# A change to a kernel

A Trainium2 kernel in Tile for eight cores. Each change is traced through the code before it is run; then its result is given, and at the end why.

## The inputs

From the reference program:

~~~python
kernel_name = 'mk_seq_preln_d1_jaxref_r8_008e20'
~~~

The reference program's inputs, by name, type and shape, before any split over the cores:

~~~text
L0_attn_x: bfloat16 [32, 256, 128]
L0_attn_W_in: bfloat16 [512, 128]
L0_attn_conv_w: bfloat16 [256, 1, 4]
L0_attn_conv_b: bfloat16 [256]
L0_attn_W_gate: bfloat16 [96, 256]
L0_attn_W_delta: bfloat16 [256, 64]
L0_attn_delta_bias: bfloat16 [256]
L0_attn_A_log: bfloat16 [256, 16]
L0_attn_D: bfloat16 [256]
L0_attn_W_out: bfloat16 [128, 256]
L0_ffn_gate_w: bfloat16 [8, 128]
L0_ffn_w_gate: bfloat16 [8, 128, 176]
L0_ffn_w_up: bfloat16 [8, 128, 176]
L0_ffn_w_down: bfloat16 [8, 176, 128]
L0_ffn_sw_gate: bfloat16 [128, 352]
L0_ffn_sw_up: bfloat16 [128, 352]
L0_ffn_sw_down: bfloat16 [352, 128]
~~~

## The kernel

This version passes the check below. Lines that stand in the diff are not repeated here, as marked.

~~~python
import numpy as np
import ml_dtypes
import concourse.bass as bass
from concourse import mybir
from concourse.kernels.custom_comms.mesh import tile_mesh_allgather_device
ALU = mybir.AluOpType
AF = mybir.ActivationFunctionType
BF = mybir.dt.bfloat16
F32 = mybir.dt.float32
AX = mybir.AxisListType.X
CORES = ("core_a", "core_b", "hbm")
GROUPS = [list(range(8))]
H2 = 2
NG = 2
S = 16
E = 8
FE = 176
NF = E * FE
NSH = 352
def input_shard_spec():
    return {"L0_attn_x": (CORES, None, None)}
def kernel(tc, ins, outs):
    nc = tc.nc
    out = outs[0][:, :, :]
    V, G, A, PE, SP = nc.vector, nc.gpsimd, nc.scalar, nc.tensor, nc.sync
    I = {k[3:]: v[(slice(None),) * len(v.shape)] for k, v in ins.items()}
    x_d = I["attn_x"]
    cst = np.zeros((128, 192), np.float32)
    cst[:, :128] = np.eye(128)
    cst[:, 128:] = np.tile(np.eye(64), (2, 1))
    cst_d = nc.inline_tensor(cst.astype(ml_dtypes.bfloat16), name="cst")
    with (
        tc.tile_pool(name="w", bufs=1) as wp,
        tc.tile_pool(name="act", bufs=1) as ap,
# ... lines 35 to 114 stand in the diff
            for b in range(nb):
                V.bn_stats(out=st[:, b, :], in_=src[:, b, :])
            for b in range(nb):
                V.bn_aggr(out=mv[:, b, :], in_=st[:, b, :])
            ve = rp.tile([128, nb], F32, name="ve")
            V.tensor_scalar(out=ve[:], in0=mv[:, :, 1], scalar1=1e-5, scalar2=None, op0=ALU.add)
            rs = rp.tile([128, nb], F32, name="rs")
            G.tensor_tensor(out=rs[:], in0=ve[:], in1=npow[:, :nb], op=ALU.pow)
            return mv, rs
        def normalise(dst, src, mv, rs, nb, eng):
            if eng is A:
                nm = rp.tile([128, nb], F32, name="nm")
                V.scalar_tensor_tensor(out=nm[:], in0=mv[:, :, 0], scalar=-1.0, in1=rs[:], op0=ALU.mult, op1=ALU.mult)
            for b in range(nb):
                if eng is A:
                    A.activation(dst[:, b, :], src[:, b, :], AF.Identity, scale=rs[:, b:b + 1], bias=nm[:, b:b + 1])
# ... lines 131 to 175 stand in the diff
        xrT = wp.tile([128, 4, 2, 128], BF, name="xrT")
        segs = []
        nsplit = 0
        for j in range(11):
            e0 = (128 * j) // FE
            e1 = (128 * j + 127) // FE
            if e0 == e1:
                segs.append([(e0, None)])
            else:
                segs.append([(e0, nsplit), (e1, nsplit + 1)])
                nsplit += 2
        wuz = wp.tile([128, nsplit, 128], BF, name="wuz")
        def prep_late():
            gs = wp.tile([8, 1], F32, name="gs")
            V.tensor_reduce(out=gs[:], in_=gw_[:], axis=AX, op=ALU.add)
            V.tensor_scalar(out=gs[:], in0=gs[:], scalar1=1.0 / 128, scalar2=None, op0=ALU.mult)
            gf = wp.tile([8, 128], F32, name="gf")
            V.tensor_scalar(out=gf[:], in0=gw_[:], scalar1=gs[:], scalar2=None, op0=ALU.subtract)
            gh = wp.tile([8, 2, 128], BF, name="gh")
            V.tensor_copy(out=gh[:, 0, :], in_=gf[:])
            V.tensor_tensor(out=gh[:, 1, :], in0=gf[:], in1=gh[:, 0, :], op=ALU.subtract)
            pt = mm_bank("pt1", BF, 1024)
            for a in range(2):
                PE.transpose(pt[:, a * 128:(a + 1) * 128], wo_[:, a * 128:(a + 1) * 128], ident)
            for i in range(2):
                PE.transpose(pt[:, 256 + 8 * i:264 + 8 * i], gh[:, i, :], ident[:8, :8])
            V.tensor_copy(out=wout[:], in_=pt[:, :256].rearrange("p (a h) -> p a h", a=2))
            V.tensor_copy(out=gwc[:], in_=pt[:, 256:272].rearrange("p (i e) -> p i e", i=2))
            pw = mm_bank("pw")
            for a in range(2):
                for i in range(2):
                    PE.matmul(pw[:, a * 8:a * 8 + 8], wo_[:, a * 128:(a + 1) * 128], gwc[:, i, :], start=(i == 0), stop=(i == 1))
            for a in range(2):
                V.tensor_copy(out=wog[:, a, 0, :], in_=pw[:, a * 8:a * 8 + 8])
                V.tensor_tensor(out=wog[:, a, 1, :], in0=pw[:, a * 8:a * 8 + 8], in1=wog[:, a, 0, :], op=ALU.subtract)
# ... lines 211 to 217 stand in the diff
                for e, z in segs[j]:
                    if z is not None:
# ... lines 220 to 330 stand in the diff
            g, q = divmod(n, 2)
            xb = px.tile([128, 2, 256], F32, name="xb", tag="x")
            for b in range(4):
                PE.matmul(xb[:].rearrange("p s (t b) -> p s b t", b=4)[:, :, b, :], duT[g][64 * q:64 * q + 64, b, a, :],
                          dgb[g][64 * q:64 * q + 64, b, 2 * sp:2 * sp + 2, :], start=True, stop=True)
            xbs[k] = xb
# ... lines 337 to 361 stand in the diff
                g, q = divmod(n, 2)
# ... lines 363 to 375 stand in the diff
                    for a in range(2):
# ... lines 377 to 408 stand in the diff
            V.tensor_reduce(out=zz[:, 0, :], in_=ex[:], axis=AX, op=ALU.add)
            V.tensor_reduce(out=zz[:, 1, :], in_=em[:], axis=AX, op=ALU.add)
            den = rp.tile([128, 2], F32, name="den")
            V.scalar_tensor_tensor(out=den[:], in0=zz[:, 0, :], scalar=1e-20, in1=zz[:, 1, :], op0=ALU.mult, op1=ALU.add)
            rd = rp.tile([128, 2], F32, name="rd")
            V.reciprocal(out=rd[:], in_=den[:])
            cm = rp.tile([128, 2, 8], BF, name="cm")
# ... lines 416 to 434 stand in the diff
                    o = pu[:, i * 256:(i + 1) * 256]
                    if j >= 11:
                        PE.matmul(o, wu[:, j * 128:(j + 1) * 128], xT[:], start=True, stop=True)
                    else:
# ... lines 439 to 448 stand in the diff
                        for c in range(2):
                            PE.matmul(pcb[:, (2 * i + c) * 128:(2 * i + c + 1) * 128],
# ... lines 451 to 492 stand in the diff
            SP.dma_start(out=out.rearrange("(r n) (t c) d -> n t r (c d)", n=4, c=2)[n], in_=every[:])
        def run(gen):
            for _ in gen:
# ... lines 496 to 533 stand in the diff
                    except StopIteration:
                        side.remove(gen)
            for gen in side:
                run(gen)
            run(stage_c(3, True))
~~~

## The check

Each version is built for the chip and then run in the instruction-level simulator with its race detector on. The run must end, and the outputs must be finite and agree with the reference within bounds. A version can fail by a data race, a semaphore race, a deadlock, NaN or inf, wrong values, a read of memory that it has not written, or a refusal by the build. The simulator fills memory that was never written with NaN and refuses most reads of bytes that still belong to an earlier tile. Tile gives a tile its slot at its first write; tiles of one tag take their slots in the order in which the code first writes them, while other ready work may be reordered; a deadlock over slots is found when the kernel is built.

## Change 1, to the kernel above

~~~diff
--- before.py
+++ after.py
@@ -35,80 +35,74 @@
         tc.tile_pool(name="rot", bufs=2) as rp,
         tc.tile_pool(name="dr", bufs=1, space=bass.MemoryType.DRAM) as dp,
         tc.tile_pool(name="psx", bufs=2, space=bass.MemoryType.PSUM) as px,
-        tc.tile_pool(name="psm", bufs=4, space=bass.MemoryType.PSUM) as pm,
-        tc.tile_pool(name="psy", bufs=2, space=bass.MemoryType.PSUM) as py,
+        tc.tile_pool(name="psm", bufs=3, space=bass.MemoryType.PSUM) as pm,
+        tc.tile_pool(name="psy", bufs=1, space=bass.MemoryType.PSUM) as py,
     ):
         def mm_bank(name, dt=F32, cols=512):
             return pm.tile([128, cols], dt, name=name, tag="mm")
         xt = [wp.tile([128, 4, 128], BF, name=f"x{g}") for g in range(NG)]
-        def load_x(g):
-            for q in range(2):
-                SP.dma_start(out=xt[g][64 * q:64 * q + 64].rearrange("p b d -> p (b d)"),
-                             in_=x_d[2 * g + q].rearrange("(t b) d -> t (b d)", b=4))
-        load_x(0)
+        xgd = x_d.rearrange("n (t b) d -> (n t) (b d)", b=4)
         cs = wp.tile([128, 192], BF, name="cs")
-        A.dma_start(out=cs[:], in_=cst_d[:, :])
         ident = cs[:, :128]
         win = wp.tile([128, 4, 128], BF, name="win")
-        A.dma_start(out=win[:], in_=I["attn_W_in"].rearrange("(a p) d -> p a d", p=128))
         cw = wp.tile([128, 2, 4], BF, name="cw")
+        wg_ = wp.tile([96, 256], BF, name="wgate")
+        wd_ = wp.tile([128, 2, 64], BF, name="wdelta")
+        cols = wp.tile([128, 3, 2], BF, name="cols")
+        alog = wp.tile([128, 2, S], BF, name="alog")
+        SP.dma_start(out=xt[0][:].rearrange("p b d -> p (b d)"), in_=xgd[:128])
+        A.dma_start(out=cs[:], in_=cst_d[:, :])
+        SP.dma_start(out=win[:], in_=I["attn_W_in"].rearrange("(a p) d -> p a d", p=128))
         A.dma_start(out=cw[:], in_=I["attn_conv_w"].rearrange("(a p) o k -> p a (o k)", p=128))
-        wg_ = wp.tile([96, 256], BF, name="wgate")
+        SP.dma_start(out=xt[1][:].rearrange("p b d -> p (b d)"), in_=xgd[128:])
+        A.dma_start(out=cols[:, 0], in_=I["attn_conv_b"].rearrange("(a p) -> p a", p=128))
         SP.dma_start(out=wg_[:], in_=I["attn_W_gate"])
-        wd_ = wp.tile([128, 2, 64], BF, name="wdelta")
         SP.dma_start(out=wd_[:], in_=I["attn_W_delta"].rearrange("(a p) r -> p a r", p=128))
-        rows = wp.tile([1, 2, 256], BF, name="rows")
-        SP.dma_start(out=rows[:, 0, :], in_=I["attn_conv_b"].unsqueeze(0))
-        SP.dma_start(out=rows[:, 1, :], in_=I["attn_delta_bias"].unsqueeze(0))
-        alog = wp.tile([128, 2, S], BF, name="alog")
-        A.dma_start(out=alog[:], in_=I["attn_A_log"].rearrange("(a p) s -> p a s", p=128))
-        dsk = wp.tile([128, 2], BF, name="dsk")
-        A.dma_start(out=dsk[:], in_=I["attn_D"].rearrange("(a p) -> p a", p=128))
-        load_x(1)
+        SP.dma_start(out=cols[:, 1], in_=I["attn_delta_bias"].rearrange("(a p) -> p a", p=128))
+        SP.dma_start(out=alog[:], in_=I["attn_A_log"].rearrange("(a p) s -> p a s", p=128))
+        SP.dma_start(out=cols[:, 2], in_=I["attn_D"].rearrange("(a p) -> p a", p=128))
         wo_ = wp.tile([128, 256], BF, name="wout")
-        SP.dma_start(out=wo_[:], in_=I["attn_W_out"])
         gw_ = wp.tile([8, 128], BF, name="gw")
-        SP.dma_start(out=gw_[:], in_=I["ffn_gate_w"])
-        xr = []
-        for n in range(4):
-            t = wp.tile([128, 2, 128], BF, name=f"xr{n}")
-            SP.dma_start(out=t[:].rearrange("p c d -> p (c d)"), in_=x_d[n].rearrange("(t c) d -> t (c d)", c=2))
-            xr.append(t)
+        xr = wp.tile([128, 4, 2, 128], BF, name="xr")
         wg = wp.tile([128, 14 * 128], BF, name="wg")
         wu = wp.tile([128, 14 * 128], BF, name="wu")
         wdn = wp.tile([128, 14, 128], BF, name="wdn")
-        G.memset(wg[:, NF + NSH:], 0.0)
-        G.memset(wu[:, NF + NSH:], 0.0)
-        G.memset(wdn[96:, 13, :], 0.0)
-        SP.dma_start(out=wg[:, :NF].rearrange("d (e f) -> d e f", e=E),
-                     in_=I["ffn_w_gate"].rearrange("e d f -> d e f"))
-        SP.dma_start(out=wg[:, NF:NF + NSH], in_=I["ffn_sw_gate"])
-        SP.dma_start(out=wu[:, :NF].rearrange("d (e f) -> d e f", e=E),
-                     in_=I["ffn_w_up"].rearrange("e d f -> d e f"))
-        SP.dma_start(out=wu[:, NF:NF + NSH], in_=I["ffn_sw_up"])
-        SP.dma_start(out=wdn[:, :11, :], in_=I["ffn_w_down"].rearrange("e f d -> (e f) d")
-                     .rearrange("(j p) d -> p j d", p=128))
-        SP.dma_start(out=wdn[:, 11:13, :], in_=I["ffn_sw_down"][:256].rearrange("(j p) d -> p j d", p=128))
-        SP.dma_start(out=wdn[:96, 13, :], in_=I["ffn_sw_down"][256:])
+        def load_late():
+            SP.dma_start(out=wo_[:], in_=I["attn_W_out"])
+            SP.dma_start(out=gw_[:], in_=I["ffn_gate_w"])
+            SP.dma_start(out=xr[:].rearrange("p n c d -> p n (c d)"), in_=x_d.rearrange("n (t c) d -> t n (c d)", c=2))
+            SP.dma_start(out=wu[:, :NF].rearrange("d (e f) -> d e f", e=E),
+                         in_=I["ffn_w_up"].rearrange("e d f -> d e f"))
+            SP.dma_start(out=wu[:, NF:NF + NSH], in_=I["ffn_sw_up"])
+            SP.dma_start(out=wg[:, :NF].rearrange("d (e f) -> d e f", e=E),
+                         in_=I["ffn_w_gate"].rearrange("e d f -> d e f"))
+            SP.dma_start(out=wg[:, NF:NF + NSH], in_=I["ffn_sw_gate"])
+            SP.dma_start(out=wdn[:, :11, :], in_=I["ffn_w_down"].rearrange("e f d -> (e f) d")
+                         .rearrange("(j p) d -> p j d", p=128))
+            SP.dma_start(out=wdn[:, 11:13, :], in_=I["ffn_sw_down"][:256].rearrange("(j p) d -> p j d", p=128))
+            SP.dma_start(out=wdn[:96, 13, :], in_=I["ffn_sw_down"][256:])
         xnT = [ap.tile([128, 2, 259], BF, name=f"xnT{g}") for g in range(NG)]
-        u = [ap.tile([128, 2, 512], BF, name=f"u{g}") for g in range(NG)]
+        u = [ap.tile([128, 2, 2, 256], BF, name=f"u{g}") for g in range(NG)]
         so = [ap.tile([128, 2, 2, 256], BF, name=f"so{g}") for g in range(NG)]
-        dl = [ap.tile([128, 2, 512], BF, name=f"dl{g}") for g in range(NG)]
-        du = [ap.tile([128, 2, 512], BF, name=f"du{g}") for g in range(NG)]
+        dl = [ap.tile([128, 2, 2, 256], BF, name=f"dl{g}") for g in range(NG)]
+        du = [ap.tile([128, 2, 2, 256], BF, name=f"du{g}") for g in range(NG)]
         duT = [ap.tile([128, 4, 2, 128], BF, name=f"duT{g}") for g in range(NG)]
         dgb = [ap.tile([128, 4, S, 64], BF, name=f"dgb{g}") for g in range(NG)]
         cbc = [ap.tile([128, 2, S, 256], BF, name=f"cbc{g}") for g in range(NG)]
         yg = [ap.tile([128, 2, 256], BF, name=f"yg{n}") for n in range(4)]
-        for g in range(NG):
-            G.memset(xnT[g][:, :, 0:3], 0.0)
-        ones = wp.tile([1, 512], BF, name="ones")
-        V.memset(ones[:], 1.0)
+        NR = 5
+        fring = [ap.tile([128, 2, 2, 256], BF, name=f"fr{i}") for i in range(NR)]
+        f1 = [ap.tile([128, 2, 2, 256], BF, name=f"f1_{i}") for i in range(16)]
+        bT = [ap.tile([128, 4, S], BF, name=f"bT{g}") for g in range(NG)]
         npow = wp.tile([128, 4], F32, name="npow")
-        V.memset(npow[:], -0.5)
-        def nat(ap_):
-            return ap_.rearrange("p (b q t) -> p q b t", b=4, q=2)
-        def tim(ap_):
-            return ap_.rearrange("p q (t b) -> p q b t", b=4)
+        ebase = wp.tile([128, 32], F32, name="ebase")
+        colf = wp.tile([128, 3, 2], F32, name="colf")
+        wint = wp.tile([128, 4, 256], BF, name="wint")
+        wot = wp.tile([128, 2, 128], BF, name="wot")
+        wbc = wp.tile([128, 2, 32], BF, name="wbc")
+        wz = wp.tile([128, 2, 256], BF, name="wz")
+        nega = wp.tile([128, 2, S], F32, name="nega")
+        ddiag = wp.tile([128, 2, 128], BF, name="ddiag")
         def ln_stats(src, nb):
             st = rp.tile([128, nb, 6], F32, name="st")
             mv = rp.tile([128, nb, 2], F32, name="mv")
@@ -131,45 +125,6 @@
                 else:
                     V.tensor_scalar(out=dst[:, b, :], in0=src[:, b, :], scalar1=mv[:, b, 0:1], scalar2=rs[:, b:b + 1],
                                     op0=ALU.subtract, op1=ALU.mult)
-        wint = wp.tile([128, 4, 256], BF, name="wint")
-        wot = wp.tile([128, 2, 128], BF, name="wot")
-        wbc = wp.tile([128, 2, 32], BF, name="wbc")
-        wz = wp.tile([128, 2, 256], BF, name="wz")
-        nega = wp.tile([128, 2, S], F32, name="nega")
-        ddiag = wp.tile([128, 2, 128], BF, name="ddiag")
-        def prep_in():
-            cwf = wp.tile([128, 2, 4], F32, name="cwf")
-            V.tensor_copy(out=cwf[:], in_=cw[:])
-            for a in range(2):
-                ps = mm_bank("ps_wint")
-                dg = rp.tile([128, 4, 128], BF, name="dgk")
-                for k in range(4):
-                    V.tensor_scalar(out=dg[:, k, :], in0=ident, scalar1=cwf[:, a, k:k + 1], scalar2=None, op0=ALU.mult)
-                PE.matmul(ps[:], win[:, a, :], dg[:].rearrange("p k h -> p (k h)"), start=True, stop=True)
-                A.copy(wint[:, :, a * 128:(a + 1) * 128], ps[:].rearrange("p (k h) -> p k h", k=4))
-        def prep_gate():
-            pt2 = mm_bank("pt2", BF, 1024)
-            for a in range(2):
-                PE.transpose(pt2[:64, a * 128:(a + 1) * 128], wd_[:, a, :], ident)
-            for a in range(2):
-                PE.transpose(pt2[:, 256 + a * 96:256 + a * 96 + 96], wg_[:, a * 128:(a + 1) * 128], ident[:96, :96])
-            for a in range(2):
-                PE.transpose(pt2[:, 512 + a * 128:512 + (a + 1) * 128], win[:, 2 + a, :], ident)
-            wdt = wp.tile([64, 256], BF, name="wdt")
-            V.tensor_copy(out=wdt[:], in_=pt2[:64, :256])
-            V.tensor_copy(out=wbc[:], in_=pt2[:, 256:448].rearrange("p (a h) -> p a h", a=2)[:, :, 64:96])
-            V.tensor_copy(out=wot[:], in_=pt2[:, 512:768].rearrange("p (a h) -> p a h", a=2))
-            psd = mm_bank("psd")
-            for a in range(2):
-                PE.matmul(psd[:, a * 256:(a + 1) * 256], wg_[:64, a * 128:(a + 1) * 128], wdt[:], start=True, stop=True)
-            A.copy(wz[:], psd[:].rearrange("p (a h) -> p a h", a=2))
-            A.activation(nega[:], alog[:], AF.Exp)
-            V.tensor_scalar(out=nega[:], in0=nega[:], scalar1=-1.0, scalar2=None, op0=ALU.mult)
-        def prep_d():
-            dskf = wp.tile([128, 2], F32, name="dskf")
-            V.tensor_copy(out=dskf[:], in_=dsk[:])
-            for a in range(2):
-                V.tensor_scalar(out=ddiag[:, a, :], in0=ident, scalar1=dskf[:, a:a + 1], scalar2=None, op0=ALU.mult)
         wout = wp.tile([128, 2, 128], BF, name="woutT")
         gwc = wp.tile([128, 2, 8], BF, name="gwc")
         wog = wp.tile([128, 2, 2, 8], BF, name="wog")
@@ -211,7 +166,7 @@
             px_ = mm_bank("pxr", BF, 1024)
             for n in range(4):
                 for c in range(2):
-                    PE.transpose(px_[:, (2 * n + c) * 128:(2 * n + c + 1) * 128], xr[n][:, c, :], ident)
+                    PE.transpose(px_[:, (2 * n + c) * 128:(2 * n + c + 1) * 128], xr[:, n, c, :], ident)
             A.copy(xrT[:].rearrange("p n c t -> p (n c t)"), px_[:])
             G.memset(wuz[:], 0.0)
             for j in range(11):
@@ -220,111 +175,182 @@
                         lo = max(128 * j, e * FE)
                         hi = min(128 * j + 128, (e + 1) * FE)
                         G.tensor_copy(out=wuz[:, z, lo - 128 * j:hi - 128 * j], in_=wu[:, lo:hi])
-        def spread_b(eng, g, bT, s0, s1):
+        def spread_b(eng, g, s0, s1):
             n = s1 - s0
             for b in range(4):
                 eng.tensor_tensor(out=dgb[g][:, b, s0:s1],
                                   in0=cs[:, 128:].unsqueeze(1).broadcast_to([128, n, 64]),
-                                  in1=bT[:, b, s0:s1].unsqueeze(2).broadcast_to([128, n, 64]), op=ALU.mult)
-        def stage_a(g, hook=None):
-            mv, rs = ln_stats(xt[g], 4)
-            yield
-            if hook:
-                hook[0]()
-            xn = rp.tile([128, 4, 128], BF, name="xn")
-            normalise(xn, xt[g], mv, rs, 4, V)
-            yield
+                                  in1=bT[g][:, b, s0:s1].unsqueeze(2).broadcast_to([128, n, 64]), op=ALU.mult)
+        def quarter(t, b):
+            return t.rearrange("p q (t b) -> p b (q t)", b=4)[:, b, :]
+        def warm(n):
+            for _ in range(n):
+                PE.matmul(wps[0][:], zero[:, :128], zero[:], start=True, stop=True)
+        zero = wp.tile([128, 512], BF, name="zero")
+        wps = []
+        def input_stage():
+            V.memset(zero[:], 0.0)
+            V.memset(npow[:], -0.5)
+            dmy = rp.tile([128, 1], F32, name="dmy")
+            A.activation(dmy[:], zero[:, 0:1], AF.Silu)
+            wps.append(mm_bank("warm"))
+            warm(8)
+            G.memset(xnT[0][:, :, 0:3], 0.0)
+            G.memset(xnT[1][:, :, 0:3], 0.0)
+            G.memset(ebase[:], float(np.e))
+            cwf = rp.tile([128, 2, 4], F32, name="cwf")
+            mv0, rs0 = ln_stats(xt[0], 4)
+            V.tensor_copy(out=cwf[:], in_=cw[:])
+            dg = []
+            for a in range(2):
+                d_ = rp.tile([128, 4, 128], BF, name="dgk")
+                dg.append(d_)
+            for k in range(4):
+                V.tensor_scalar(out=dg[0][:, k, :], in0=ident, scalar1=cwf[:, 0, k:k + 1], scalar2=None, op0=ALU.mult)
+            G.tensor_copy(out=colf[:, 0], in_=cols[:, 0])
+            ps0 = mm_bank("ps_wint")
+            PE.matmul(ps0[:], win[:, 0, :], dg[0][:].rearrange("p k h -> p (k h)"), start=True, stop=True)
+            A.copy(wint[:, :, 0:128], ps0[:].rearrange("p (k h) -> p k h", k=4))
+            xn0 = rp.tile([128, 4, 128], BF, name="xn")
+            normalise(xn0, xt[0], mv0, rs0, 4, V)
+            pt2 = mm_bank("pt2", BF, 1024)
+            for a in range(2):
+                PE.transpose(pt2[:, 512 + a * 128:512 + (a + 1) * 128], win[:, 2 + a, :], ident)
             tp = mm_bank("tpx", BF, 1024)
             for b in range(4):
-                PE.transpose(tp[:, b * 128:(b + 1) * 128], xn[:, b, :], ident)
-            A.copy(tim(xnT[g][:, :, 3:]), nat(tp[:, :512]))
-            if hook:
-                hook[1]()
-            yield
-            pus = []
-            for a in range(2):
+                PE.transpose(tp[:, b * 128:(b + 1) * 128], xn0[:, b, :], ident)
+            A.copy(xnT[0][:, :, 3:].rearrange("p q (t b) -> p q b t", b=4),
+                   tp[:, :512].rearrange("p (b q t) -> p q b t", b=4, q=2))
+            for k in range(4):
+                V.tensor_scalar(out=dg[1][:, k, :], in0=ident, scalar1=cwf[:, 1, k:k + 1], scalar2=None, op0=ALU.mult)
+            ps1 = mm_bank("ps_wint")
+            PE.matmul(ps1[:], win[:, 1, :], dg[1][:].rearrange("p k h -> p (k h)"), start=True, stop=True)
+            V.tensor_copy(out=wint[:, :, 128:256], in_=ps1[:].rearrange("p (k h) -> p k h", k=4))
+            def conv(g, a):
                 pu = mm_bank("pu")
                 for k in range(4):
                     PE.matmul(pu[:], wint[:, k, a * 128:(a + 1) * 128], xnT[g][:, :, k:k + 256],
-                              start=(k == 0), stop=False)
-                PE.matmul(pu[:], rows[:, 0, a * 128:(a + 1) * 128], ones[:], start=False, stop=True)
-                pus.append(pu)
-                if g == 0:
-                    A.activation(nat(u[g][:, a]), tim(pu[:].rearrange("p (q t) -> p q t", q=2)), AF.Silu)
+                              start=(k == 0), stop=(k == 3))
+                A.activation(u[g][:, a].rearrange("p q t -> p (q t)"), pu[:], AF.Silu, bias=colf[:, 0, a:a + 1])
+            conv(0, 0)
+            for a in range(2):
+                PE.transpose(pt2[:64, a * 128:(a + 1) * 128], wd_[:, a, :], ident)
+            for a in range(2):
+                PE.transpose(pt2[:, 256 + a * 96:256 + a * 96 + 96], wg_[:, a * 128:(a + 1) * 128], ident[:96, :96])
+            wdt = wp.tile([64, 256], BF, name="wdt")
+            V.tensor_copy(out=wdt[:], in_=pt2[:64, :256])
+            V.tensor_copy(out=wbc[:], in_=pt2[:, 256:448].rearrange("p (a h) -> p a h", a=2)[:, :, 64:96])
+            V.tensor_copy(out=wot[:], in_=pt2[:, 512:768].rearrange("p (a h) -> p a h", a=2))
+            conv(0, 1)
+            psd = mm_bank("psd")
+            for a in range(2):
+                PE.matmul(psd[:, a * 256:(a + 1) * 256], wg_[:64, a * 128:(a + 1) * 128], wdt[:], start=True, stop=True)
+            V.tensor_copy(out=wz[:], in_=psd[:].rearrange("p (a h) -> p a h", a=2))
+            G.tensor_copy(out=colf[:, 1:], in_=cols[:, 1:])
+            alf = rp.tile([128, 2, S], F32, name="alf")
+            G.tensor_copy(out=alf[:], in_=alog[:])
+            G.tensor_tensor(out=alf[:].rearrange("p a s -> p (a s)"), in0=ebase[:], in1=alf[:].rearrange("p a s -> p (a s)"), op=ALU.pow)
+            G.tensor_scalar(out=nega[:], in0=alf[:], scalar1=-1.0, scalar2=0.0, op0=ALU.mult, op1=ALU.add)
+            mv1, rs1 = ln_stats(xt[1], 4)
+            pzs = {}
+            def delta(g):
+                for m in range(2):
+                    pz = px.tile([128, 512], F32, name="pz", tag="x")
+                    for a in range(2):
+                        PE.matmul(pz[:], wz[:, a, m * 128:(m + 1) * 128], u[g][:, a].rearrange("p q t -> p (q t)"),
+                                  start=(a == 0), stop=(a == 1))
+                    pzs[g, m] = pz
+            def bc(g):
+                pb = mm_bank("pb")
+                for b in range(4):
+                    for a in range(2):
+                        PE.matmul(pb[:, b * S:(b + 1) * S], quarter(u[g][:, a], b), wbc[:, a, :16],
+                                  start=(a == 0), stop=(a == 1))
+                V.tensor_copy(out=bT[g][:], in_=pb[:, :64].rearrange("p (b s) -> p b s", b=4))
+                pc = mm_bank("pc")
+                for a in range(2):
+                    PE.matmul(pc[:S, :], wbc[:, a, 16:32], u[g][:, a].rearrange("p q t -> p (q t)"), start=(a == 0), stop=(a == 1))
+                csb = rp.tile([S, 2, 256], BF, name="csb")
+                V.tensor_copy(out=csb[:], in_=pc[:S, :].rearrange("p (q t) -> p q t", q=2))
+                cdr = dp.tile([2, S, 256], BF, name=f"cdr{g}")
+                SP.dma_start(out=cdr[:, :, :].rearrange("q s t -> s q t"), in_=csb[:])
+                for i in range(4):
+                    for q in range(2):
+                        SP.dma_start(out=cbc[g][:, q, 4 * i:4 * i + 4],
+                                     in_=cdr[q, 4 * i:4 * i + 4].unsqueeze(0).broadcast_to([128, 4, 256]))
+            def outgate(g):
+                for a in range(2):
+                    po = mm_bank("po")
+                    PE.matmul(po[:], wot[:, a, :], xnT[g][:, :, 3:], start=True, stop=True)
+                    A.activation(so[g][:, a].rearrange("p q t -> p (q t)"), po[:], AF.Silu)
+            delta(0)
+            outgate(0)
+            bc(0)
+            xn1 = rp.tile([128, 4, 128], BF, name="xn")
+            normalise(xn1, xt[1], mv1, rs1, 4, V)
+            for b in range(4):
+                PE.transpose(tp[:, 512 + b * 128:512 + (b + 1) * 128], xn1[:, b, :], ident)
+            A.copy(xnT[1][:, :, 3:].rearrange("p q (t b) -> p q b t", b=4),
+                   tp[:, 512:].rearrange("p (b q t) -> p q b t", b=4, q=2))
+            conv(1, 0)
+            conv(1, 1)
+            outgate(1)
+            spread_b(V, 0, 0, 4)
+            spread_b(G, 0, 8, 12)
+            spread_b(G, 0, 12, 16)
+            def softplus(g):
+                for m in range(2):
+                    A.activation(dl[g][:, m].rearrange("p q t -> p (q t)"), pzs[g, m][:], AF.Softplus, bias=colf[:, 1, m:m + 1])
+            softplus(0)
+            delta(1)
+            bc(1)
+            softplus(1)
+            for m in range(2):
+                V.tensor_tensor(out=du[0][:, m], in0=dl[0][:, m], in1=u[0][:, m], op=ALU.mult)
+            spread_b(V, 0, 4, 8)
+            transpose_du(0)
+            for i in range(NR):
+                G.memset(fring[i][:, :, :, 0:1], 0.0)
+            for i in range(16):
+                G.memset(f1[i][:, :, :, 0:1], 0.0)
+            for a in range(2):
+                V.tensor_scalar(out=ddiag[:, a, :], in0=ident, scalar1=colf[:, 2, a:a + 1], scalar2=None, op0=ALU.mult)
+        def transpose_du(g):
+            for a in range(2):
+                td = mm_bank("td", BF, 1024)
+                for b in range(4):
+                    PE.transpose(td[:, b * 128:(b + 1) * 128], quarter(du[g][:, a], b), ident)
+                V.tensor_copy(out=duT[g][:, :, a, :], in_=td[:, :512].rearrange("p (b h) -> p b h", b=4))
+        def fill():
+            for m in range(2):
+                V.tensor_tensor(out=du[1][:, m], in0=dl[1][:, m], in1=u[1][:, m], op=ALU.mult)
+                yield
+            for s0 in range(0, 16, 2):
+                spread_b(V if s0 % 4 == 0 else G, 1, s0, s0 + 2)
+                yield
+            transpose_du(1)
             yield
-            pos = []
-            for a in range(2):
-                po = mm_bank("po")
-                PE.matmul(po[:], wot[:, a, :], xnT[g][:, :, 3:], start=True, stop=True)
-                pos.append(po)
-            while g == 1 and ready["burst"] is False:
-                yield
-            for a in range(2):
-                if g == 1:
-                    A.activation(nat(u[g][:, a]), tim(pus[a][:].rearrange("p (q t) -> p q t", q=2)), AF.Silu)
-            for a in range(2):
-                A.activation(so[g][:, a], pos[a][:].rearrange("p (q t) -> p q t", q=2), AF.Silu)
-            yield
-            pzs = []
-            for m in range(2):
-                pz = mm_bank("pz")
-                for a in range(2):
-                    PE.matmul(pz[:], wz[:, a, m * 128:(m + 1) * 128], u[g][:, a], start=(a == 0), stop=False)
-                PE.matmul(pz[:], rows[:, 1, m * 128:(m + 1) * 128], ones[:], start=False, stop=True)
-                pzs.append(pz)
-                A.activation(dl[g][:, m], pz[:], AF.Softplus)
-            pb = mm_bank("pb")
-            for b in range(4):
-                for a in range(2):
-                    PE.matmul(pb[:, b * S:(b + 1) * S], u[g][:, a, b * 128:(b + 1) * 128], wbc[:, a, :16],
-                              start=(a == 0), stop=(a == 1))
-            bT = rp.tile([128, 4, S], BF, name="bT")
-            V.tensor_copy(out=bT[:], in_=pb[:, :64].rearrange("p (b s) -> p b s", b=4))
-            if g == 0:
-                for s0 in (4, 8, 12):
-                    spread_b(G, g, bT, s0, s0 + 4)
-                spread_b(V, g, bT, 0, 4)
-            pc = mm_bank("pc")
-            for a in range(2):
-                PE.matmul(pc[:S, :], wbc[:, a, 16:32], u[g][:, a], start=(a == 0), stop=(a == 1))
-            csb = rp.tile([S, 2, 256], BF, name="csb")
-            A.copy(tim(csb[:]), nat(pc[:S, :]))
-            cdr = dp.tile([2, S, 256], BF, name=f"cdr{g}")
-            SP.dma_start(out=cdr[:, :, :].rearrange("q s t -> s q t"), in_=csb[:])
-            for q in range(2):
-                SP.dma_start(out=cbc[g][:, q], in_=cdr[q].unsqueeze(0).broadcast_to([128, S, 256]))
-            yield
-            for m in range(2):
-                V.tensor_tensor(out=du[g][:, m], in0=dl[g][:, m], in1=u[g][:, m], op=ALU.mult)
-            yield
-            td = mm_bank("td", BF, 1024)
-            for a in range(2):
-                for b in range(4):
-                    PE.transpose(td[:, (a * 4 + b) * 128:(a * 4 + b + 1) * 128], du[g][:, a, b * 128:(b + 1) * 128], ident)
-                (V if g == 0 else A_).tensor_copy(out=duT[g][:, :, a, :], in_=td[:, a * 512:(a + 1) * 512].rearrange("p (b h) -> p b h", b=4))
-            if g == 1:
-                for s0 in range(0, 16, 2):
-                    yield
-                    spread_b(G, g, bT, s0, s0 + 2)
-        class A_:
-            @staticmethod
-            def tensor_copy(out, in_):
-                A.copy(out, in_)
+            G.memset(wg[:, NF + NSH:], 0.0)
+            G.memset(wu[:, NF + NSH:], 0.0)
+            G.memset(wdn[96:, 13, :], 0.0)
+            load_late()
+            for _ in range(10):
+                yield
+            prep_late()
         fs = {}
-        ready = {"burst": False}
-        def exps():
-            for g in range(NG):
-                for a in range(2):
-                    for s4 in range(S // 4):
-                        f = rp.tile([128, 2, 4, 256], BF, name="f", bufs=12)
-                        fs[g, a, s4] = f
-                        for s in range(4):
-                            A.activation(tim(f[:, :, s, :]), nat(dl[g][:, a]), AF.Exp,
-                                         scale=nega[:, a, 4 * s4 + s:4 * s4 + s + 1])
-                            if s == 3:
-                                V.memset(f[:, :, :, 0:1], 0.0)
-                            yield
-        chunks = [(n, a, sp) for n in range(4) for a in range(2) for sp in range(8)]
+        def exps(g):
+            for a in range(2):
+                for sp in range(8):
+                    i = a * 8 + sp
+                    f = fring[i % NR] if g == 0 else f1[i]
+                    for s in range(2):
+                        A.activation(f[:, :, s, 1:], dl[g][:, a, :, 1:], AF.Exp,
+                                     scale=nega[:, a, 2 * sp + s:2 * sp + s + 1])
+                        fs[g, a, sp] = f
+                        yield
+        chunks = [(n, a, sp) for a in range(2) for sp in range(8) for n in range(2)]
+        chunks += [(n, a, sp) for n in (2, 3) for a in range(2) for sp in range(8)]
+        K = len(chunks)
         xbs, chs, yps = {}, {}, {}
         def emit_x(k):
             n, a, sp = chunks[k]
@@ -337,25 +363,23 @@
         def emit_scan(k):
             n, a, sp = chunks[k]
             g, q = divmod(n, 2)
-            hs = rp.tile([128, 2, 256], BF, name="hs", bufs=3)
+            hs = rp.tile([128, 2, 256], BF, name="hs", bufs=4)
             V.tensor_tensor_scan(out=hs[:].rearrange("p s t -> p (s t)"),
-                                 data0=fs[g, a, sp // 2][:, q, 2 * (sp % 2):2 * (sp % 2) + 2].rearrange("p s t -> p (s t)"),
+                                 data0=fs[g, a, sp][:, q].rearrange("p s t -> p (s t)"),
                                  data1=xbs.pop(k)[:].rearrange("p s t -> p (s t)"),
                                  initial=0.0, op0=ALU.mult, op1=ALU.add)
             ch = rp.tile([128, 2, 256], BF, name="ch", bufs=4)
-            G.tensor_tensor(out=ch[:], in0=hs[:], in1=cbc[g][:, q, 2 * sp:2 * sp + 2], op=ALU.mult)
+            (V if k >= K - 2 else G).tensor_tensor(out=ch[:], in0=hs[:], in1=cbc[g][:, q, 2 * sp:2 * sp + 2], op=ALU.mult)
             chs[k] = ch
         def emit_y(k):
             n, a, sp = chunks[k]
+            g, q = divmod(n, 2)
             if sp == 0:
-                yps[n, a] = py.tile([128, 256], F32, name="yp", tag="y")
+                yps[n, a] = py.tile([128, 256], F32, name="yp", tag="y", bufs=2)
+                PE.matmul(yps[n, a][:], ddiag[:, a, :], u[g][:, a, q, :], start=True, stop=False)
             ch = chs.pop(k)
             for s in range(2):
-                PE.matmul(yps[n, a][:], ident, ch[:, s, :], start=(sp == 0 and s == 0), stop=False)
-            if sp == 7:
-                g, q = divmod(n, 2)
-                PE.matmul(yps[n, a][:].rearrange("p (t b) -> p b t", b=4), ddiag[:, a, :], nat(u[g][:, a])[:, q],
-                          start=False, stop=True)
+                PE.matmul(yps[n, a][:], ident, ch[:, s, :], start=False, stop=(sp == 7 and s == 1))
         def emit_yg(k):
             n, a, sp = chunks[k]
             if sp == 7:
@@ -363,13 +387,15 @@
                 V.tensor_tensor(out=yg[n][:, a], in0=yps.pop((n, a))[:], in1=so[g][:, a, q], op=ALU.mult)
         def stage_c(n, fast):
             ygc = yg[n][:].rearrange("p a (t c) -> p a c t", c=2)
+            def project(dst, close):
+                for c in range(2):
+                    for a in range(2):
+                        PE.matmul(dst[:, c, :], ygc[:, a, c, :], wout[:, a, :], start=(c == 0 and a == 0), stop=False)
+                    PE.matmul(dst[:, c, :], ident, xr[:, n, c, :], start=False, stop=(close and c == 1))
             pp = mm_bank("p1")
             p1 = pp[:, :256].rearrange("p (b d) -> p b d", b=2)
             pl = pp[:, 256:272]
-            for c in range(2):
-                for a in range(2):
-                    PE.matmul(p1[:, c, :], ygc[:, a, c, :], wout[:, a, :], start=(a == 0), stop=False)
-                PE.matmul(p1[:, c, :], ident, xr[n][:, c, :], start=False, stop=True)
+            project(p1, True)
             for c in range(2):
                 k = 0
                 for i in range(2):
@@ -377,32 +403,40 @@
                         PE.matmul(pl[:, c * 8:c * 8 + 8], ygc[:, a, c, :], wog[:, a, i, :], start=(k == 0), stop=False)
                         k += 1
                     PE.matmul(pl[:, c * 8:c * 8 + 8], xrT[:, n, c, :], gwc[:, i, :], start=False, stop=(i == 1))
-            yield
-            x1 = rp.tile([128, 2, 128], F32, name="x1")
-            A.copy(x1[:], p1)
             lr = rp.tile([128, 2, 8], F32, name="lr")
-            V.tensor_copy(out=lr[:], in_=pl.rearrange("p (b e) -> p b e", b=2))
+            if fast:
+                x1 = p1
+            else:
+                x1 = rp.tile([128, 2, 128], F32, name="x1")
+                A.copy(x1[:], p1)
+                A.copy(lr[:], pl.rearrange("p (b e) -> p b e", b=2))
             yield
             mv, rs = ln_stats(x1, 2)
+            if fast:
+                V.tensor_copy(out=lr[:], in_=pl.rearrange("p (b e) -> p b e", b=2))
             mx = rp.tile([128, 2, 8], F32, name="mx")
             for b in range(2):
                 V.max(out=mx[:, b, :], in_=lr[:, b, :])
+            ls = rp.tile([128, 2, 8], F32, name="ls")
+            V.tensor_tensor(out=ls[:], in0=lr[:], in1=mx[:, :, 0:1].broadcast_to([128, 2, 8]), op=ALU.subtract)
             mk = rp.tile([128, 2, 8], F32, name="mk")
             V.tensor_tensor(out=mk[:], in0=lr[:], in1=mx[:, :, 1:2].broadcast_to([128, 2, 8]), op=ALU.is_ge)
-            ls = rp.tile([128, 2, 8], F32, name="ls")
-            V.tensor_tensor(out=ls[:], in0=lr[:], in1=mx[:, :, 0:1].broadcast_to([128, 2, 8]), op=ALU.subtract)
             yield
+            ex = rp.tile([128, 2, 8], F32, name="ex")
+            V.tensor_tensor(out=ls[:], in0=ls[:], in1=rs[:].unsqueeze(2).broadcast_to([128, 2, 8]), op=ALU.mult)
+            G.tensor_tensor(out=ex[:].rearrange("p b e -> p (b e)"), in0=ebase[:, :16],
+                            in1=ls[:].rearrange("p b e -> p (b e)"), op=ALU.pow)
             xn = rp.tile([128, 2, 128], BF, name="xn2")
             normalise(xn, x1, mv, rs, 2, V if fast else A)
-            ex = rp.tile([128, 2, 8], F32, name="ex")
-            for c in range(2):
-                A.activation(ex[:, c, :], ls[:, c, :], AF.Exp, scale=rs[:, c:c + 1])
             yield
             tp = mm_bank("tp2", BF, 1024)
             for b in range(2):
                 PE.transpose(tp[:, b * 128:(b + 1) * 128], xn[:, b, :], ident)
             xT = rp.tile([128, 256], BF, name="xT")
-            (V if fast else A_).tensor_copy(out=xT[:], in_=tp[:, :256])
+            if fast:
+                V.tensor_copy(out=xT[:], in_=tp[:, :256])
+            else:
+                A.copy(xT[:], tp[:, :256])
             em = rp.tile([128, 2, 8], F32, name="em")
             V.tensor_tensor(out=em[:], in0=mk[:], in1=ex[:], op=ALU.mult)
             zz = rp.tile([128, 2, 2], F32, name="zz")
@@ -416,19 +450,22 @@
             V.scalar_tensor_tensor(out=cm[:], in0=em[:], scalar=2.5, in1=rd[:].unsqueeze(2).broadcast_to([128, 2, 8]),
                                    op0=ALU.mult, op1=ALU.mult)
             yield
-            order = (6, 0, 1, 2, 3, 4, 5)
-            sgs = {}
+            sgs, ups = {}, {}
+            xc = rp.tile([128, 8, 256], BF, name="xc", bufs=2)
+            hT = rp.tile([128, 14, 256], BF, name="hT")
+            pds = []
+            def start_down():
+                pds.append(py.tile([128, 2, 128], F32, name="pd"))
+                project(pds[0], False)
             def gate(jp):
                 pg = mm_bank("pg")
                 for i in range(2):
                     j = 2 * jp + i
                     PE.matmul(pg[:, i * 256:(i + 1) * 256], wg[:, j * 128:(j + 1) * 128], xT[:], start=True, stop=True)
-                sg = rp.tile([128, 512], BF, name="sg", bufs=7)
+                sg = rp.tile([128, 512], BF, name="sg", bufs=6)
                 A.activation(sg[:], pg[:], AF.Silu)
                 sgs[jp] = sg
-            xc = rp.tile([128, 8, 256], BF, name="xc", bufs=1)
-            hT = rp.tile([128, 14, 256], BF, name="hT")
-            def up(jp):
+            def up(jp, evac):
                 pu = mm_bank("pup")
                 for i in range(2):
                     j = 2 * jp + i
@@ -439,10 +476,22 @@
                         for z_, (e, z) in enumerate(segs[j]):
                             w = wu[:, j * 128:(j + 1) * 128] if z is None else wuz[:, z, :]
                             PE.matmul(o, w, xc[:, e, :], start=(z_ == 0), stop=(z_ == len(segs[j]) - 1))
-                V.tensor_tensor(out=hT[:, 2 * jp:2 * jp + 2, :].rearrange("p j t -> p (j t)"), in0=sgs[jp][:], in1=pu[:], op=ALU.mult)
+                if evac:
+                    us = rp.tile([128, 512], BF, name="us", bufs=3)
+                    A.copy(us[:], pu[:])
+                    pu = us
+                ups[jp] = pu
+            def glu(jp):
+                V.tensor_tensor(out=hT[:, 2 * jp:2 * jp + 2, :].rearrange("p j t -> p (j t)"), in0=sgs.pop(jp)[:], in1=ups.pop(jp)[:], op=ALU.mult)
+            def down(c, jps):
+                for jp in jps:
+                    for j in (2 * jp, 2 * jp + 1):
+                        PE.matmul(pds[0][:, c, :], hT[:, j, c * 128:(c + 1) * 128], wdn[:, j, :], start=False,
+                                  stop=(j == 11 and c == 1))
             if fast:
                 gate(6)
                 gate(0)
+                start_down()
                 for e in range(0, E, 2):
                     pcb = mm_bank("pcb")
                     for i in range(2):
@@ -451,42 +500,54 @@
                                       cm[:, c, e + i:e + i + 1].broadcast_to([128, 128]), ident, start=True, stop=True)
                     V.tensor_tensor(out=xc[:, e:e + 2, :], in0=xT[:].unsqueeze(1).broadcast_to([128, 2, 256]),
                                     in1=pcb[:].rearrange("p (e t) -> p e t", e=2), op=ALU.mult)
-                up(6)
-                for i in range(6):
-                    if i < 5:
-                        gate(i + 1)
-                    up(i)
+                up(6, False)
+                glu(6)
+                for jp in range(6):
+                    if jp < 5:
+                        gate(jp + 1)
+                    up(jp, False)
+                    glu(jp)
             else:
                 tcm = mm_bank("tcm", BF, 1024)
                 for c in range(2):
                     PE.transpose(tcm[:8, c * 128:(c + 1) * 128], cm[:, c, :], ident)
                 cmT = rp.tile([8, 256], BF, name="cmT")
-                V.tensor_copy(out=cmT[:], in_=tcm[:8, :256])
+                A.copy(cmT[:], tcm[:8, :256])
                 cmd = dp.tile([8, 256], BF, name=f"cmd{n}")
                 SP.dma_start(out=cmd[:], in_=cmT[:])
                 cmb = rp.tile([128, 8, 256], BF, name="cmb", bufs=1)
                 SP.dma_start(out=cmb[:], in_=cmd[:, :].unsqueeze(0).broadcast_to([128, 8, 256]))
-                for jp in order[:4]:
-                    gate(jp)
-                yield
-                for jp in order[4:]:
-                    gate(jp)
-                yield
-                up(6)
-                yield
-                yield
-                V.tensor_tensor(out=xc[:], in0=xT[:].unsqueeze(1).broadcast_to([128, 8, 256]), in1=cmb[:], op=ALU.mult)
+                gate(6)
+                yield
+                up(6, True)
+                yield
+                gate(0)
+                glu(6)
+                yield
+                gate(1)
+                for e in (2, 4, 6):
+                    G.tensor_tensor(out=xc[:, e:e + 1], in0=xT[:].unsqueeze(1), in1=cmb[:, e:e + 1], op=ALU.mult)
+                for e0, e1 in ((0, 2), (3, 4), (5, 6), (7, 8)):
+                    V.tensor_tensor(out=xc[:, e0:e1], in0=xT[:].unsqueeze(1).broadcast_to([128, e1 - e0, 256]),
+                                    in1=cmb[:, e0:e1], op=ALU.mult)
+                yield
                 for jp in range(6):
+                    up(jp, True)
+                    if jp < 4:
+                        gate(jp + 2)
+                    if jp:
+                        glu(jp - 1)
                     yield
-                    up(jp)
-                yield
-            pd = py.tile([128, 2, 128], F32, name="pd", tag="y")
+                start_down()
+                glu(5)
+                yield
+                down(0, (6, 0, 1))
+                down(1, (6, 0, 1))
+                yield
+            res = rp.tile([128, 2, 128], BF, name="res")
             for c in range(2):
-                for j in (12, 13, 0, 1, 2, 3, 4, 5, 6, 7, 8, 9, 10, 11):
-                    PE.matmul(pd[:, c, :], hT[:, j, c * 128:(c + 1) * 128], wdn[:, j, :], start=(j == 12), stop=(j == 11))
-            yield
-            res = rp.tile([128, 2, 128], BF, name="res")
-            V.tensor_tensor(out=res[:], in0=pd[:], in1=x1[:], op=ALU.add)
+                down(c, (6, 0, 1, 2, 3, 4, 5) if fast else (2, 3, 4, 5))
+            A.copy(res[:], pds[0][:])
             every = rp.tile([128, 8, 256], BF, name="every", bufs=1)
             tile_mesh_allgather_device(tc, every[:], res[:].rearrange("p c d -> p (c d)"), "R p f -> S p R f",
                                        replica_groups=GROUPS)
@@ -496,38 +557,27 @@
                 pass
         ET = mybir.EngineType
         with tc.manual_schedule(engines={ET.DVE, ET.Activation, ET.PE, ET.Pool}):
-            run(stage_a(0, hook=(prep_in, prep_gate)))
-            prep_d()
-            ex_it = exps()
-            for _ in range(4):
-                next(ex_it)
+            input_stage()
+            ex0, ex1 = exps(0), exps(1)
+            def step(gen, n):
+                for _ in range(n):
+                    next(gen, None)
+            step(ex0, 4)
             emit_x(0)
             side = []
-            starts = {1: [stage_a(1)], 19: [stage_c(0, False)], 35: [stage_c(1, False)], 51: [stage_c(2, False)]}
-            done = 4
-            K = len(chunks)
+            starts = {1: [fill()], 35: [stage_c(0, False)], 39: [stage_c(1, False)], 51: [stage_c(2, False)]}
             for k in range(K + 3):
-                if k == 4:
-                    prep_late()
                 if k + 1 < K:
                     emit_x(k + 1)
-                if done < 32:
-                    want = min(32, 4 + 3 * (k + 1))
-                else:
-                    if not ready["burst"]:
-                        ready["burst"] = True
-                    want = 32 if k < 16 else min(64, 32 + 2 * (k - 15))
-                while done < want:
-                    next(ex_it)
-                    done += 1
+                step(ex0, 1)
+                step(ex1, 1)
                 if k < K:
                     emit_scan(k)
                 if 2 <= k < K + 2:
                     emit_y(k - 2)
                 if k >= 3:
                     emit_yg(k - 3)
-                for gen in starts.get(k, ()):
-                    side.append(gen)
+                side += starts.get(k, [])
                 for gen in list(side):
                     try:
                         next(gen)
~~~

### Trace

1. The hunks, in order.
 - Pools: `psm` goes from 4 to 3 and `psy` to 1. Loads are merged (`xgd`, `cols`, one `xr`, `load_late`). `u`, `dl`, `du` become [128,2,2,256]. `fring`, `f1`, `bT`, `ebase`, `colf` are new; the prep functions go.
 - `prep_late`: index `xr[:, n, c, :]`.
 - `stage_a` becomes `input_stage`, `fill` and `transpose_du`; `exps(g)` and the chunk order change; `hs` gets 4 buffers.
 - `emit_y`: the `ddiag` matmul goes first, under tag "y" with `bufs=2`.
 - `stage_c`: `project`, a `pow` softmax, `us` evacuation, `glu`, split `down`, and the residual inside PSUM.
 - Driver: new start points 1, 35, 39, 51.

2. PSUM space. Tag x has 2 banks, mm 3, "y" 2 by its own `bufs=2`, and `pd` 1. The sum is 8, and the Trainium skill gives 8 banks per partition. It fits exactly.

3. SBUF. The old `f` took 12 × 4096 B = 48 KiB. The new rings take 21 × 2048 B = 42 KiB. `xc` adds 4 KiB, `us` 3, `hs` 1, and `sg` drops 1. Growth is about 1 KiB, with small columns besides; no total is needed.

4. Can three mm slots lock up `input_stage`? First writes run warm, ps0, pt2, tp, ps1, pu, pu, psd, po, po, pb, pc, pu... The long holder is `tp`, kept until `tp[:, 512:]` is copied after `bc(0)`. `tp` takes the slot of `warm` or ps0. `warm` ends with eight matmuls, and ps0 ends with `A.copy(wint...)`, which waits only for earlier PE work. ps1 then takes the next free slot and V frees it; the first pu takes that slot. pt2 is freed by the `wot` copy, and from then `tp` leaves two slots for short tiles. Every needed release stands earlier in the code than the allocation, so no cycle closes on PE, V or A.

5. Tag x in the same stage. `delta(0)` takes both slots; `softplus(0)` on A frees them. Its predecessors on A are `outgate(1)` activations, whose matmuls precede `delta(1)` on PE. `delta(1)` therefore waits for work that can finish. `softplus(1)` frees both before `emit_x(0)` and `emit_x(1)`.

6. Time layout. `xnT` was and is in (t b) order, so `pu` is in plain time order and `u` now keeps it. `quarter` groups (q t): strides 256 and 4 with t=64 merge, since 64·4=256, giving 128 columns. The transpose puts (q,t) on partitions, and `emit_x` reads `64 * q:64 * q + 64`, which matches. `xb` is viewed as "(t b)", so scan data are in time order; `cbc` comes from `csb` without a permutation, consistent with it. `ddiag` reads `u[g][:, a, q, :]`, again time order. Closed.

7. Biases and powers. `colf[:, 0]` is copied by G before `conv(0, 0)`, and `colf[:, 1:]` before softplus and `ddiag`. `nega` is −(e^alog) through `ebase`, memset first on G. The [128,32] shapes agree. All G operands here are SBUF.

8. Decay rings. Column 0 is zeroed by G once, and the exps write `1:` only, so it stays zero on reuse. At loop k, 5+k steps of `ex0` are done: k=0 has tiles 0 and 1, k=31 has all 16. Chunk k reads tile k//2, so it is written. The furthest tile being written is about k//2+2, within five ring slots, and the overwritten tile's scans precede it. `ex1` has run 32 steps by k=31; chunk 32 starts on `f1[0]`.

9. The "y" slots under interleaving. n=0 and n=1 hold two banks. Chunks 14 and 15 finish a=0; `emit_yg(14)` is at k=17, `emit_y(16)` at k=18, `emit_yg(15)` at k=18, `emit_y(17)` at k=19. Each release comes first. At the change to n=2, `emit_yg(30)` is at k=33 and `emit_y(32)` at k=34. The start matmul covers all 256 columns of its own bank, so later ones accumulate properly.

10. `fill`. At k=1,2 it writes `du[1]`, k=3..10 `dgb[1]`, k=11 `duT[1]`, k=12 `load_late`, k=22 `prep_late`. The first read of `duT[1]` and `dgb[1]` is `emit_x(32)` at k=31. `stage_c(0)` at k=35 finds `yg[0]` complete at k=33; n=1 completes at k=34, n=2 at k=50 before 51, n=3 at k=66, the last trip.

11. Could `project` with one start lose c=1? Its first matmul clears the bits of the whole bank, so c=1 first overwrites and then adds, as the Trainium skill states for groups in disjoint columns. In `pp`, `pl` starts after `p1` is finished; clearing bits leaves data. In `pd` nothing else uses start, so `down` in pieces adds onto yg·W + x. That replaces the dropped `x1` addition, and all seven jp are covered once per c.

12. Overlap of stages four trips apart, 17 segments each. `pd` lives for segments 14–16: k=49..51 for stage 0, 53..55 for stage 1. `sg` peaks: stage 0 in segment 11 momentarily has 4, stage 1 entering segment 7 adds the 1 or 2 still open, at most 6. `us` peaks at three: stage 0 with two around its `glu(jp - 1)`, stage 1 with one. `cmb` is read in segment 7 and rewritten by the next stage at segment 8's trip. `xT` and `hT` have two slots, and stage 2 reaches them after stage 0 ends. G writes `xc` 2, 4, 6, V the other five: all eight.

13. Fast path. `x1 = p1` is PSUM read by V only, one PSUM input per instruction. `glu` there takes SBUF `sg` and one PSUM `pu`. `pp`, `tp2`, `pg` fit three slots.

14. Weighing. No fault is met. The riskiest new access is the long-lived `tp` with three mm slots, closed by the earlier releases of `warm`, ps0 and pt2; next is the shared start in `pd`, closed by `start=(c == 0 and a == 0)`. The remaining doubt is slot bookkeeping in the build. The forecast is a pass.

Verdict before the run: it passes the check (chance of passing: 80 in 100).

### Result

The version passed the check.

## Why change 1 passed

A near version deadlocked:

~~~text
concourse.bass_interp.DeadlockException: Deadlock detected!
Tile xc_1268 (needed by I-1380, InstTensorTensor from kernel.py::533) is waiting for a slot of tag 'xc' (without tag= or offset=, a tile's tag is its name) of pool 'rot' (bufs=1); all of that tag's slots are held by xc_1189.
If the tiles on a line above must be live at the same time, raise bufs= for their tag or give some of them another tag.
Core 0, ins I-1381, InstTensorTensor from kernel.py::533 deadlocked waiting for instruction I-1380, InstTensorTensor from kernel.py::533 to start in instruction I-1381
[cut]
~~~

From that version to this one (the hunks that bear on the fault; 6 others are left out):

~~~diff
--- before.py
+++ after.py
@@ -459,7 +452,10 @@
             yield
             sgs, ups = {}, {}
-            xc = rp.tile([128, 8, 256], BF, name="xc", bufs=1)
+            xc = rp.tile([128, 8, 256], BF, name="xc", bufs=2)
             hT = rp.tile([128, 14, 256], BF, name="hT")
-            pd = y_half().rearrange("p (c d) -> p c d", c=2)
+            pds = []
+            def start_down():
+                pds.append(py.tile([128, 2, 128], F32, name="pd"))
+                project(pds[0], False)
             def gate(jp):
                 pg = mm_bank("pg")
@@ -574,5 +566,5 @@
             emit_x(0)
             side = []
-            starts = {1: [fill()], 35: [stage_c(0, False)], 37: [stage_c(1, False)], 51: [stage_c(2, False)]}
+            starts = {1: [fill()], 35: [stage_c(0, False)], 39: [stage_c(1, False)], 51: [stage_c(2, False)]}
             for k in range(K + 3):
                 if k + 1 < K:
~~~

The easiest place to break is the slot of `xc` while stages 0 and 1 overlap. Counting segments from 0, stage 0 starts at k=35, writes `xc` in segment 7 (k=42) and reads it in `up(0)` to `up(5)`, k=43..48. Stage 1 starts at 39 and writes its own `xc` at k=46, before those reads end. `xc = rp.tile([128, 8, 256], BF, name="xc", bufs=2)` gives it the other slot. Stage 2 writes at k=58, after stage 1's last read at k=52.

The near version had `bufs=1` and `37: [stage_c(1, False)]`, so stage 1's write came at k=44 if its segments were those printed here (six hunks are left out). The message says I-1380 waits for tag 'xc', held by xc_1189, and I-1381 waits for I-1380. The rest of the cycle is likely, from the code: V's `xc` writes wait as well; stage 1's own `up(0)` at k=45 reads that `xc`; PE stops there, before stage 0's `up(3)` to `up(5)`, whose reads must end to free the slot.

The deciding rule comes from the message and the stated slot rule: a tile waits at its first write for a free slot of its tag. With `bufs=1` and a start of 39, the same walk still closes: stage 1's `up(0)` at k=47 stands before stage 0's `up(5)`. Not run.

On a chip. No chip run of this version is shown, and a pass in the simulator leaves that open.

The trace in hindsight. The forecast was right. Step 12 decided it in method: it laid the stages four trips apart and counted `pd`, `sg`, `us`, `cmb`, `xT` and `hT`. But step 12 says of `xc` only who writes its eight parts. It never counts its two slots, although stage 0's reads (k=43..48) span stage 1's write (k=46), and that is where the near version died. Step 14 names `tp` as the riskiest place instead. The pass settles step 14's doubt about slot bookkeeping in the build, and with it the `tp` order of step 4 and the tag x order of step 5.

To carry over. When a change makes generator stages overlap under a fixed engine order, list for every rotating tag the trip of the next stage's first write against the trip of the last stage's last read, and count the slots needed, including tags set apart by their own `bufs=`.
